# Attention inner loop on the tensor engine: width and placement of the probability-times-V products, and repeated score products

A Trainium2 kernel in raw Bass, reviewed for correctness before it was run.

## The reference

~~~python
import numpy as np
import jax
import jax.numpy as jnp
def _softmax(x, axis=-1):
    return jax.nn.softmax(x, axis=axis)
def _gelu(x):
    return jax.nn.gelu(x, approximate=True)
def _silu(x):
    return jax.nn.silu(x)
def _sigmoid(x):
    return jax.nn.sigmoid(x)
def _layernorm(x, axis=-1, eps=1e-05):
    m = jnp.mean(x, axis=axis, keepdims=True)
    v = jnp.var(x, axis=axis, keepdims=True)
    return (x - m) / jnp.sqrt(v + eps)
def _scatter_add(tgt, idx, src, axis=0):
    return tgt.at[idx].add(src)
def _segment_sum(src, seg, n):
    return jax.ops.segment_sum(src, seg, n)
kernel_name = 'mk_audio_tower_d1_tok_aud1d768_r4_f2a7bf'
def setup_inputs(seed: int=0):
    np.random.seed(seed)
    _w = jnp.asarray
    def _rec_inputs():
        import jax
        import jax.numpy as jnp
        _rk = jax.random.key(seed)
        x = -6.41493e-05 + 1.00002 * jax.random.normal(jax.random.fold_in(_rk, 1), (16, 120000), jnp.float32)
        return x
    x = _rec_inputs()
    def _L0_tok_setup():
        import jax, jax.numpy as jnp
        import numpy as np
        import math
        SR = 4000
        FRAME_LEN = 100
        FRAME_STEP = 160
        N_FILTERS = 40
        N_MFCC = 13
        EMBED = 192
        BATCH = 64
        AUDIO_LEN = 40000
        N_FFT_BINS = FRAME_LEN // 2 + 1
        def _mel_filterbank():
            low_mel = 2595.0 * math.log10(1.0 + 0.0 / 700.0)
            high_mel = 2595.0 * math.log10(1.0 + SR // 2 / 700.0)
            mel_points = np.linspace(low_mel, high_mel, N_FILTERS + 2)
            hz_points = 700.0 * (10.0 ** (mel_points / 2595.0) - 1.0)
            bin_points = np.floor((FRAME_LEN + 1) * hz_points / SR)
            filt = np.zeros((N_FILTERS, N_FFT_BINS), dtype=np.float32)
            for i in range(1, N_FILTERS + 1):
                l, c, r = (bin_points[i - 1], bin_points[i], bin_points[i + 1])
                for j in range(int(l), int(c)):
                    filt[i - 1, j] = (j - l) / (c - l)
                for j in range(int(c), int(r)):
                    filt[i - 1, j] = (r - j) / (r - c)
            return jnp.asarray(filt)
        def _dct_matrix():
            k = np.arange(N_MFCC)[:, None]
            j = np.arange(N_FILTERS)[None, :]
            m = np.cos(np.pi * k * (2 * j + 1) / (2 * N_FILTERS)) * math.sqrt(2.0 / N_FILTERS)
            return jnp.asarray(m.astype(np.float32))
        key = jax.random.key(seed)
        kx, kw = jax.random.split(key)
        x = jax.random.normal(kx, (BATCH, AUDIO_LEN), dtype=jnp.float32)
        bound = 1.0 / math.sqrt(N_MFCC)
        w_proj = jax.random.uniform(kw, (N_MFCC, EMBED), minval=-bound, maxval=bound, dtype=jnp.float32)
        b_proj = jnp.zeros((EMBED,), dtype=jnp.float32)
        return {'x': x, 'mel_filters': _mel_filterbank(), 'dct': _dct_matrix(), 'w_proj': w_proj, 'b_proj': b_proj}
    _L0_tok_all = _L0_tok_setup()
    _L0_tok_in = {k: v for k, v in _L0_tok_all.items() if k in ('mel_filters', 'dct', 'w_proj', 'b_proj')}
    del _L0_tok_all
    def _L0_attn_setup():
        import jax, jax.numpy as jnp
        import numpy as np
        NUM_HEADS = 12
        def _split_heads(x, N, S):
            return x.reshape(N, S, NUM_HEADS, -1).transpose(0, 2, 1, 3)
        key = jax.random.key(seed)
        ks = jax.random.split(key, 12)
        N, S, E, R, RM = (8, 256, 192, 96, 64)
        hd = E // NUM_HEADS
        s = 0.02
        return {'hidden_states': jax.random.normal(ks[0], (N, S, E), dtype=jnp.float32), 'U_Q': jax.random.normal(ks[1], (R, E), dtype=jnp.float32) * s, 'V_Q': jax.random.normal(ks[2], (E, R), dtype=jnp.float32) * s, 'U_K': jax.random.normal(ks[3], (R, E), dtype=jnp.float32) * s, 'V_K': jax.random.normal(ks[4], (E, R), dtype=jnp.float32) * s, 'U_V': jax.random.normal(ks[5], (R, E), dtype=jnp.float32) * s, 'V_V': jax.random.normal(ks[6], (E, R), dtype=jnp.float32) * s, 'bias_q': jax.random.normal(ks[7], (E,), dtype=jnp.float32) * s, 'bias_k': jax.random.normal(ks[8], (E,), dtype=jnp.float32) * s, 'bias_v': jax.random.normal(ks[9], (E,), dtype=jnp.float32) * s, 'M_U': jax.random.normal(ks[10], (hd, RM), dtype=jnp.float32) * 0.1, 'M_V': jax.random.normal(ks[11], (RM, hd), dtype=jnp.float32) * 0.1}
    _L0_attn_all = _L0_attn_setup()
    _L0_attn_in = {k: v for k, v in _L0_attn_all.items() if k in ('U_Q', 'V_Q', 'U_K', 'V_K', 'U_V', 'V_V', 'bias_q', 'bias_k', 'bias_v', 'M_U', 'M_V')}
    del _L0_attn_all
    def _L0_ffn_setup():
        import jax, jax.numpy as jnp
        import numpy as np
        B, S, D = (2, 256, 192)
        I = 96
        E = 8
        G = 4
        TOPK_GROUPS = 2
        K = 2
        ROUTE_SCALE = 1.0
        ALPHA, LIMIT = (1.702, 7.0)
        def swiglu(h):
            xg = jnp.minimum(h[..., ::2], LIMIT)
            xl = jnp.clip(h[..., 1::2], -LIMIT, LIMIT)
            return xg * jax.nn.sigmoid(ALPHA * xg) * (xl + 1.0)
        def gate(x, gate_w, gate_b):
            scores = jax.nn.softmax(jnp.einsum('td,ed->te', x, gate_w).astype(jnp.float32), axis=-1)
            original_scores = scores
            s = scores + gate_b
            T = x.shape[0]
            sg = s.reshape(T, G, E // G)
            group_scores = jnp.sum(jax.lax.top_k(sg, 2)[0], axis=-1)
            _, gidx = jax.lax.top_k(group_scores, TOPK_GROUPS)
            keep = jnp.any(jax.nn.one_hot(gidx, G, dtype=jnp.bool_), axis=1)
            sg = jnp.where(keep[:, :, None], sg, -jnp.inf)
            s = sg.reshape(T, E)
            _, idx = jax.lax.top_k(s, K)
            w = jnp.take_along_axis(original_scores, idx, axis=1) * ROUTE_SCALE
            return (w.astype(x.dtype), idx)
        def expert_ffn(x, W1, B1, W3, B3, W2, B2):
            h1 = jnp.einsum('td,edh->teh', x, W1) + B1
            h3 = jnp.einsum('td,edh->teh', x, W3) + B3
            g = swiglu(h1 * h3)
            return jnp.einsum('tei,eid->ted', g, W2) + B2
        def shared_ffn(x, Ws1, Bs1, Ws3, Bs3, Ws2, Bs2):
            h = (x @ Ws1 + Bs1) * (x @ Ws3 + Bs3)
            return swiglu(h) @ Ws2 + Bs2
        key = jax.random.key(seed)
        ks = jax.random.split(key, 16)
        sc = 0.02
        inp = {'x': jax.random.normal(ks[0], (B, S, D), jnp.float32), 'gate_w': jax.random.normal(ks[1], (E, D), jnp.float32) * sc, 'gate_b': jax.random.normal(ks[2], (E,), jnp.float32) * sc, 'W1': jax.random.normal(ks[3], (E, D, 2 * I), jnp.float32) * sc, 'B1': jax.random.normal(ks[4], (E, 2 * I), jnp.float32) * sc, 'W3': jax.random.normal(ks[5], (E, D, 2 * I), jnp.float32) * sc, 'B3': jax.random.normal(ks[6], (E, 2 * I), jnp.float32) * sc, 'W2': jax.random.normal(ks[7], (E, I, D), jnp.float32) * sc, 'B2': jax.random.normal(ks[8], (E, D), jnp.float32) * sc, 'Ws1': jax.random.normal(ks[9], (D, 2 * I), jnp.float32) * sc, 'Bs1': jax.random.normal(ks[10], (2 * I,), jnp.float32) * sc, 'Ws3': jax.random.normal(ks[11], (D, 2 * I), jnp.float32) * sc, 'Bs3': jax.random.normal(ks[12], (2 * I,), jnp.float32) * sc, 'Ws2': jax.random.normal(ks[13], (I, D), jnp.float32) * sc, 'Bs2': jax.random.normal(ks[14], (D,), jnp.float32) * sc}
        return inp
    _L0_ffn_all = _L0_ffn_setup()
    _L0_ffn_in = {k: v for k, v in _L0_ffn_all.items() if k in ('gate_w', 'gate_b', 'W1', 'B1', 'W3', 'B3', 'W2', 'B2', 'Ws1', 'Bs1', 'Ws3', 'Bs3', 'Ws2', 'Bs2')}
    del _L0_ffn_all
    return {'x': x, 'L0_tok_mel_filters': _L0_tok_in['mel_filters'], 'L0_tok_dct': _L0_tok_in['dct'], 'L0_tok_w_proj': _L0_tok_in['w_proj'], 'L0_tok_b_proj': _L0_tok_in['b_proj'], 'L0_attn_U_Q': _L0_attn_in['U_Q'], 'L0_attn_V_Q': _L0_attn_in['V_Q'], 'L0_attn_U_K': _L0_attn_in['U_K'], 'L0_attn_V_K': _L0_attn_in['V_K'], 'L0_attn_U_V': _L0_attn_in['U_V'], 'L0_attn_V_V': _L0_attn_in['V_V'], 'L0_attn_bias_q': _L0_attn_in['bias_q'], 'L0_attn_bias_k': _L0_attn_in['bias_k'], 'L0_attn_bias_v': _L0_attn_in['bias_v'], 'L0_attn_M_U': _L0_attn_in['M_U'], 'L0_attn_M_V': _L0_attn_in['M_V'], 'L0_ffn_gate_w': _L0_ffn_in['gate_w'], 'L0_ffn_gate_b': _L0_ffn_in['gate_b'], 'L0_ffn_W1': _L0_ffn_in['W1'], 'L0_ffn_B1': _L0_ffn_in['B1'], 'L0_ffn_W3': _L0_ffn_in['W3'], 'L0_ffn_B3': _L0_ffn_in['B3'], 'L0_ffn_W2': _L0_ffn_in['W2'], 'L0_ffn_B2': _L0_ffn_in['B2'], 'L0_ffn_Ws1': _L0_ffn_in['Ws1'], 'L0_ffn_Bs1': _L0_ffn_in['Bs1'], 'L0_ffn_Ws3': _L0_ffn_in['Ws3'], 'L0_ffn_Bs3': _L0_ffn_in['Bs3'], 'L0_ffn_Ws2': _L0_ffn_in['Ws2'], 'L0_ffn_Bs2': _L0_ffn_in['Bs2']}
def reference(x, L0_tok_mel_filters, L0_tok_dct, L0_tok_w_proj, L0_tok_b_proj, L0_attn_U_Q, L0_attn_V_Q, L0_attn_U_K, L0_attn_V_K, L0_attn_U_V, L0_attn_V_V, L0_attn_bias_q, L0_attn_bias_k, L0_attn_bias_v, L0_attn_M_U, L0_attn_M_V, L0_ffn_gate_w, L0_ffn_gate_b, L0_ffn_W1, L0_ffn_B1, L0_ffn_W3, L0_ffn_B3, L0_ffn_W2, L0_ffn_B2, L0_ffn_Ws1, L0_ffn_Bs1, L0_ffn_Ws3, L0_ffn_Bs3, L0_ffn_Ws2, L0_ffn_Bs2):
    import jax
    import jax.numpy as jnp
    def _L0_tok_ref(x, mel_filters, dct, w_proj, b_proj):
        import jax, jax.numpy as jnp
        import numpy as np
        import math
        SR = 4000
        FRAME_LEN = 100
        FRAME_STEP = 160
        N_FILTERS = 40
        N_MFCC = 13
        EMBED = 192
        BATCH = 64
        AUDIO_LEN = 40000
        N_FFT_BINS = FRAME_LEN // 2 + 1
        def _mel_filterbank():
            low_mel = 2595.0 * math.log10(1.0 + 0.0 / 700.0)
            high_mel = 2595.0 * math.log10(1.0 + SR // 2 / 700.0)
            mel_points = np.linspace(low_mel, high_mel, N_FILTERS + 2)
            hz_points = 700.0 * (10.0 ** (mel_points / 2595.0) - 1.0)
            bin_points = np.floor((FRAME_LEN + 1) * hz_points / SR)
            filt = np.zeros((N_FILTERS, N_FFT_BINS), dtype=np.float32)
            for i in range(1, N_FILTERS + 1):
                l, c, r = (bin_points[i - 1], bin_points[i], bin_points[i + 1])
                for j in range(int(l), int(c)):
                    filt[i - 1, j] = (j - l) / (c - l)
                for j in range(int(c), int(r)):
                    filt[i - 1, j] = (r - j) / (r - c)
            return jnp.asarray(filt)
        def _dct_matrix():
            k = np.arange(N_MFCC)[:, None]
            j = np.arange(N_FILTERS)[None, :]
            m = np.cos(np.pi * k * (2 * j + 1) / (2 * N_FILTERS)) * math.sqrt(2.0 / N_FILTERS)
            return jnp.asarray(m.astype(np.float32))
        B, T = x.shape
        n_frames = 1 + (T - FRAME_LEN) // FRAME_STEP
        idx = jnp.arange(n_frames)[:, None] * FRAME_STEP + jnp.arange(FRAME_LEN)[None, :]
        frames = x[:, idx]
        window = 0.54 - 0.46 * jnp.cos(2.0 * jnp.pi * jnp.arange(FRAME_LEN, dtype=jnp.float32) / (FRAME_LEN - 1))
        windowed = frames * window
        fft = jnp.fft.rfft(windowed, axis=-1)
        power = fft.real ** 2 + fft.imag ** 2
        mel_energies = jnp.einsum('bnf,mf->bnm', power, mel_filters)
        log_energies = jnp.log(mel_energies + 1e-06)
        mfcc = jnp.einsum('bnm,km->bnk', log_energies, dct)
        out = mfcc @ w_proj + b_proj
        return out
    def _L0_attn_ref(hidden_states, U_Q, V_Q, U_K, V_K, U_V, V_V, bias_q, bias_k, bias_v, M_U, M_V):
        import jax, jax.numpy as jnp
        import numpy as np
        NUM_HEADS = 12
        def _split_heads(x, N, S):
            return x.reshape(N, S, NUM_HEADS, -1).transpose(0, 2, 1, 3)
        N, S, E = hidden_states.shape
        hd = E // NUM_HEADS
        scale = 1.0 / jnp.sqrt(jnp.asarray(hd, hidden_states.dtype))
        q = hidden_states @ V_Q @ U_Q + bias_q
        k = hidden_states @ V_K @ U_K + bias_k
        v = hidden_states @ V_V @ U_V + bias_v
        q = _split_heads(q, N, S)
        k = _split_heads(k, N, S)
        v = _split_heads(v, N, S)
        qm = jnp.einsum('bhsd,dr->bhsr', q, M_U)
        km = jnp.einsum('rd,bhtd->bhrt', M_V, k)
        attn = jnp.einsum('bhsr,bhrt->bhst', qm, km) * scale
        attn = jax.nn.softmax(attn, axis=-1)
        out = jnp.einsum('bhst,bhtd->bhsd', attn, v)
        out = out.transpose(0, 2, 1, 3).reshape(N, S, E)
        return out
    def _L0_ffn_ref(x, gate_w, gate_b, W1, B1, W3, B3, W2, B2, Ws1, Bs1, Ws3, Bs3, Ws2, Bs2):
        import jax, jax.numpy as jnp
        import numpy as np
        B, S, D = (2, 256, 192)
        I = 96
        E = 8
        G = 4
        TOPK_GROUPS = 2
        K = 2
        ROUTE_SCALE = 1.0
        ALPHA, LIMIT = (1.702, 7.0)
        def swiglu(h):
            xg = jnp.minimum(h[..., ::2], LIMIT)
            xl = jnp.clip(h[..., 1::2], -LIMIT, LIMIT)
            return xg * jax.nn.sigmoid(ALPHA * xg) * (xl + 1.0)
        def gate(x, gate_w, gate_b):
            scores = jax.nn.softmax(jnp.einsum('td,ed->te', x, gate_w).astype(jnp.float32), axis=-1)
            original_scores = scores
            s = scores + gate_b
            T = x.shape[0]
            sg = s.reshape(T, G, E // G)
            group_scores = jnp.sum(jax.lax.top_k(sg, 2)[0], axis=-1)
            _, gidx = jax.lax.top_k(group_scores, TOPK_GROUPS)
            keep = jnp.any(jax.nn.one_hot(gidx, G, dtype=jnp.bool_), axis=1)
            sg = jnp.where(keep[:, :, None], sg, -jnp.inf)
            s = sg.reshape(T, E)
            _, idx = jax.lax.top_k(s, K)
            w = jnp.take_along_axis(original_scores, idx, axis=1) * ROUTE_SCALE
            return (w.astype(x.dtype), idx)
        def expert_ffn(x, W1, B1, W3, B3, W2, B2):
            h1 = jnp.einsum('td,edh->teh', x, W1) + B1
            h3 = jnp.einsum('td,edh->teh', x, W3) + B3
            g = swiglu(h1 * h3)
            return jnp.einsum('tei,eid->ted', g, W2) + B2
        def shared_ffn(x, Ws1, Bs1, Ws3, Bs3, Ws2, Bs2):
            h = (x @ Ws1 + Bs1) * (x @ Ws3 + Bs3)
            return swiglu(h) @ Ws2 + Bs2
        inp_shape = x.shape
        xt = x.reshape(-1, D)
        w, idx = gate(xt, gate_w, gate_b)
        combine = jnp.einsum('tk,tke->te', w, jax.nn.one_hot(idx, E, dtype=w.dtype))
        per_expert = expert_ffn(xt, W1, B1, W3, B3, W2, B2)
        routed = jnp.einsum('ted,te->td', per_expert, combine)
        out = routed + shared_ffn(xt, Ws1, Bs1, Ws3, Bs3, Ws2, Bs2)
        return out.reshape(inp_shape)
    h = _L0_tok_ref(x, L0_tok_mel_filters, L0_tok_dct, L0_tok_w_proj, L0_tok_b_proj)
    h = h + _L0_attn_ref(_layernorm(h, axis=-1), L0_attn_U_Q, L0_attn_V_Q, L0_attn_U_K, L0_attn_V_K, L0_attn_U_V, L0_attn_V_V, L0_attn_bias_q, L0_attn_bias_k, L0_attn_bias_v, L0_attn_M_U, L0_attn_M_V)
    h = h + _L0_ffn_ref(_layernorm(h, axis=-1), L0_ffn_gate_w, L0_ffn_gate_b, L0_ffn_W1, L0_ffn_B1, L0_ffn_W3, L0_ffn_B3, L0_ffn_W2, L0_ffn_B2, L0_ffn_Ws1, L0_ffn_Bs1, L0_ffn_Ws3, L0_ffn_Bs3, L0_ffn_Ws2, L0_ffn_Bs2)
    return h
_drawn_inputs = setup_inputs
def setup_inputs(seed=0):
    import zlib
    import numpy as np
    out = dict(_drawn_inputs(seed))
    spreads = {'L0_tok_b_proj': (0.0, 0.333)}
    factors = {'L0_attn_U_Q': 8.0,
     'L0_attn_V_Q': 8.0,
     'L0_attn_U_K': 8.0,
     'L0_attn_V_K': 8.0,
     'L0_attn_U_V': 4.494,
     'L0_attn_V_V': 4.145,
     'L0_attn_bias_q': 8.0,
     'L0_attn_bias_v': 8.0,
     'L0_attn_M_U': 8.0,
     'L0_attn_M_V': 8.0,
     'L0_ffn_gate_w': 8.0,
     'L0_ffn_gate_b': 200.0,
     'L0_ffn_W1': 8.0,
     'L0_ffn_B1': 8.0,
     'L0_ffn_W3': 8.0,
     'L0_ffn_B3': 8.0,
     'L0_ffn_W2': 8.0,
     'L0_ffn_B2': 59.602,
     'L0_ffn_Ws1': 8.0,
     'L0_ffn_Bs1': 8.0,
     'L0_ffn_Ws3': 8.0,
     'L0_ffn_Bs3': 8.0,
     'L0_ffn_Ws2': 8.0,
     'L0_ffn_Bs2': 59.436,
     'L0_attn_bias_k': 64.0}
    for name, (base, spread) in spreads.items():
        noise = np.random.default_rng([zlib.crc32(name.encode()), seed]).standard_normal(out[name].shape)
        drawn = base * np.exp(spread * noise) if base else spread * noise
        out[name] = jnp.asarray(drawn.astype(out[name].dtype))
    for name, factor in factors.items():
        out[name] = (out[name] * factor).astype(out[name].dtype)
    return out
~~~

## The kernel before

This version passed the check below.

Parts that the change does not touch are left out, as marked.

~~~python
import concourse.bass as bass
from concourse import mybir
from contextlib import ExitStack
import itertools
B, T = 16, 120000
FRAME, STEP = 100, 160
NF = 1 + (T - FRAME) // STEP
BINS = FRAME // 2 + 1
NMEL, NMFCC = 40, 13
E, R, RM = 192, 96, 64
H, D = 12, 16
HG, G3 = 4, 3
TP, J = 125, 6
HC = 375
NX, I = 8, 96
NE1 = NX + 1
NFF = NE1 * I
CH = (NFF + 127) // 128
U = 2 * CH
ALPHA, LIMIT, EPS = 1.702, 7.0, 1e-5
XS = 1024.0
QPARTS = (0, 0, 1)
KPARTS = (0, 1, 0)
SLOTS = len(QPARTS)
KROWS = SLOTS * D
MROWS = 2
HP = HG // 2
MSCALE = 32768.0
TILES = HG * J
LEAD = TILES + 8
NPAIR = B * G3 * TILES
PV_COLS = ((0, 188), (188, 375), (375, 563), (563, 750))
PV_FROM = HG + 1
PV_LAST = range(len(PV_COLS) * (J - 1), len(PV_COLS) * J)
TURN_O = 3
MT_AT = 18
NPRE, NPREP = 9, 4
PRE_AFTER = {2: (0, 1), 6: (2,), 8: (3,), 10: (4,), 12: (5,), 14: (6,), 16: (7,), 19: (8,)}
PRE_RESTS = {k + 1: tiles[0] - 2 for k, tiles in PRE_AFTER.items() if 2 <= tiles[0] < 6}
PREP_AFTER = {14: (0, 1), 18: (2,), 20: (3,)}
def schedule(prep=False, pre=None, a_tiles=TILES):
    tiles = []
    for k in range(TILES):
        tiles.append(("A", k) if k < a_tiles else ("M", k) if k == MT_AT and a_tiles > 15 else None)
        tiles.append(("B", k))
        if prep:
            tiles += [("F", i) for i in PREP_AFTER.get(k, ())]
        if pre is not None:
            tiles += [("P", i, pre) for i in PRE_AFTER.get(k, ())]
    return tiles + [None] * (-len(tiles) % 3)
def first_schedule():
    tiles = [("P", i, 0) for i in range(NPRE)]
    tiles += [("P", i, 1) for i in range(NPRE)]
    tiles += [("A", n - LEAD) for n in range(LEAD)] + [None]
    assert len(tiles) % 3 == 0
    return tiles
class Chain:
    def __init__(self, eng, sem, per):
        self.eng, self.sem, self.k, self.per, self.m = eng, sem, 0, per, 0
    def begin(self, m):
        self.m, self.k = m, 0
    def link(self, ins):
        self.k += 1
        ins.then_inc(self.sem, 1)
        self.eng.wait_ge(self.sem, self.per * self.m + self.k)
    def end(self):
        assert self.per == self.k, (self.per, self.k)
def build(nc, x, melT, dct, w_proj, b_proj, vqT, uqh, vkT, uk, vvT, uv, bqh, bk, bv, muT, mv, gwT, gb,
          w1, b1, w3, b3, w2, b2, dft, ident, tri4, tri8, sel, out):
    fp32, bf16, fp16, i32 = mybir.dt.float32, mybir.dt.bfloat16, mybir.dt.float16, mybir.dt.int32
    ALU, ACT, AX = mybir.AluOpType, mybir.ActivationFunctionType, mybir.AxisListType
    ctx = ExitStack()
    with ctx:
        def sb(name, shape, dt):
            return ctx.enter_context(nc.sbuf_tensor(name, shape, dt))
        def sem(name):
            return ctx.enter_context(nc.semaphore(name))
        h0_dram = nc.dram_tensor("h0_scratch", (B, TP, J * E), fp32, kind="Internal").ap()
        qk_dram = nc.dram_tensor("qk_scratch", (B, 2, 2, E, NF), fp16, kind="Internal").ap()
        v_dram = nc.dram_tensor("v_scratch", (B, TP, J * H * 32), fp32, kind="Internal").ap()
        idf = sb("idf", [128, 128], fp32)
        idh = sb("idh", [128, 128], fp16)
        big = sb("big", [128, 2 * HG * NF], fp32)
        probs = big[0:TP, :].rearrange("p (s h c) -> p s h c", s=2, h=HG)
        frames = big[0:TP, 0:4 * J * FRAME].rearrange("p (q j s) -> p q j s", q=4, j=J)
        o_ = 4 * J * FRAME
        frT = big[0:FRAME, o_:o_ + NF]
        power = big[0:FRAME, o_ + NF:o_ + 2 * NF]
        logm = big[0:64, o_ + 2 * NF:o_ + 3 * NF]
        h0t = sb("h0t", [TP, 2, J * E], fp32)
        hA = h0t[:, 0, :].rearrange("p (j e) -> p j e", j=J)
        hB = h0t[:, 1, :].rearrange("p (j e) -> p j e", j=J)
        hn1 = sb("hn1", [TP, J, 256], fp32)
        hP = hn1[:, :, 0:E]
        hn2 = sb("hn2", [TP, J, 256], fp32)
        qs = sb("qs", [128, G3, HP * NF], fp16)
        ks = sb("ks", [128, G3, HP * NF], fp16)
        parts = sb("parts", [128, 4, 2, NF], fp16)
        rest = sb("rest", [128, 2, NF], fp32)
        xA = sb("xA", [128, NF], fp32)
        xB = sb("xB", [128, NF], fp32)
        V = sb("V", [TP, G3, J, HG, 32], fp32)
        vtmp = sb("vtmp", [TP, J, H, 32], fp32)
        OT = sb("OT", [128, NF], fp32)
        x2Ah = sb("x2Ah", [128, NF], fp16)
        x2Al = sb("x2Al", [128, NF], fp16)
        x2B = sb("x2B", [128, NF], fp16)
        wAh = sb("wAh", [128, 2, 2 * NFF], fp16)
        wAl = sb("wAl", [128, 2, 2 * NFF], fp16)
        wBh = sb("wBh", [128, 2, 2 * NFF], fp16)
        wBl = sb("wBl", [128, 2, 2 * NFF], fp16)
        gwh = sb("gwh", [128, 2, NX], fp16)
        gwl = sb("gwl", [128, 2, NX], fp16)
        w2s = sb("w2s", [128, CH, E], fp32)
        b2s = sb("b2s", [NE1, E], fp32)
        wq = sb("wq", [128, 2, E], fp32)
        wk = sb("wk", [128, 2, E], fp32)
        wv = sb("wv", [128, 2, E], fp32)
        h1s = sb("h1s", [128, 2, 2, HC], fp32)
        hh = rest[:, 0, :].rearrange("p (n c) -> p n c", n=2)
        xg = sb("xg", [128, HC], fp32)
        xl = rest[:, 1, 0:HC]
        th = sb("th", [128, HC], fp32)
        ga = rest[:, 1, HC:NF]
        gt = sb("gt", [128, 2, HC], fp32)
        gg = sb("gg", [128, 3, HC], fp32)
        selb = sb("selb", [4 * NE1, CH * 128], bf16)
        cTb = sb("cTb", [4 * NE1, NF], bf16)
        cT = sb("cT", [NE1, NF], fp32)
        lT = sb("lT", [NX, NF], fp32)
        fb = sb("fb", [128, 6, 2 * CH], fp32)
        wmx = sb("wmx", [128, 12], fp32)
        wsc = sb("wsc", [128, 24], fp32)
        wst0 = sb("wst0", [128, 2 * NFF], fp32)
        wst1 = sb("wst1", [128, 2 * NFF], fp32)
        dfts = sb("dfts", [FRAME, FRAME], fp32)
        melS = sb("melS", [FRAME, NMEL], fp32)
        wc = sb("wc", [64, E], fp32)
        lneps = sb("lneps", [128, 1], fp32)
        neghalf = sb("neghalf", [TP, J], fp32)
        idle = sb("idle", [1, 64], fp32)
        negone = sb("negone", [TP, J], fp32)
        st = sb("st", [TP, J, 6], fp32)
# ... lines 144 to 147 left out
        rstd = sb("rstd", [TP, 2, J], fp32)
        negp = sb("negp", [TP, 2 * TILES], fp32)
        negm = sb("negm", [TP, TILES], fp32)
        mpart = sb("mpart", [TP, 3, TILES], fp16)
        mTs = sb("mTs", [2 * TILES, TP], fp16)
        rsum = sb("rsum", [TP, TILES], fp32)
        onrm = sb("onrm", [TP, TILES, D], fp32)
        lg = sb("lg", [TP, J, NX], fp32)
        sc = sb("sc", [TP, J, NX], fp32)
        sbia = sb("sbia", [TP, J, NX], fp32)
        rj = sb("rj", [TP, 4, J], fp32)
        r4 = sb("r4", [TP, 4, TILES], fp32)
        cmp1 = sb("cmp1", [TP, J, NX * NX], fp32)
        cmp2 = sb("cmp2", [TP, J, NX * NX], fp32)
# ... lines 162 to 185 left out
        ps = ctx.enter_context(nc.psum_tensor("ps", [128, 8, 512], fp32))
# ... lines 187 to 203 left out
        maxrows_loaded = [sem(f"maxrows_loaded{g}") for g in range(G3)]
        a_done, max_done, b_done, exp_done, pv_done = sem("a_done"), sem("max_done"), sem("b_done"), sem("exp_done"), sem("pv_done")
        mparts_ready, max_turned, mT_ready = sem("mparts_ready"), sem("max_turned"), sem("mT_ready")
        o_copied, o_turned, norm_done = sem("o_copied"), sem("o_turned"), sem("norm_done")
# ... lines 208 to 220 left out
        MUL, ADD, SUB, MAX, MIN = ALU.mult, ALU.add, ALU.subtract, ALU.max, ALU.min
# ... lines 222 to 237 left out
        def tile_read(tile, b, g):
# ... lines 239 to 241 left out
            if kind == "B":
                return exp_done, 72 * b + 24 * g + k + 1
            if kind == "M":
                return mT_ready, 3 * b + g + 2
# ... lines 246 to 251 left out
        PLAIN, FIRST = schedule(), first_schedule()
        SECTIONS = (schedule(prep=True), PLAIN, schedule(pre=2))
        LAST_A = 2 * TILES - LEAD
        def in_slot(tiles):
            return [(tile, p % 3) for p, tile in enumerate(tiles) if tile is not None]
        block = ctx.enter_context(nc.Block())
        @block.sync
        def _(sp):
# ... lines 260 to 306 left out
            def load_stacks(m, g):
                free_at = None if isinstance(m, int) and m == 0 else sp.snap(72 * m + 24 * g - 48)
                used_at = None if isinstance(m, int) and m == 0 else sp.snap(18 * m + 6 * g - 12)
                if g == 0:
                    sp.wait_ge(parts_stored, 64 * (m + 1))
                if free_at is not None:
                    sp.wait_ge(b_done, free_at)
                h0 = g * HG * D
                for i, (stack, order) in enumerate(((ks, KPARTS), (qs, QPARTS))):
                    for q in range(2):
                        for s, part in enumerate(order):
                            src = qk_dram[bass.ds(m, 1), 1 - i, part, h0:h0 + HG * D, :].rearrange("o (c r d) t -> (o r) d c t", r=2, d=D)[q]
                            dst = stack[64 * q + D * s:64 * q + D * s + D, g, :].rearrange("p (c t) -> p c t", c=HP)
                            sp.dma_start(dst, src).then_inc(stacks_loaded[g], 16)
                if g == 0:
                    sp.wait_ge(v_stored, 16 * (m + 1))
                if used_at is not None:
                    sp.wait_ge(pv_done, used_at)
                src = v_dram[bass.ds(m, 1)].rearrange("o p (j c) -> (o p) j c", j=J)[:, :, 128 * g:128 * g + 128]
                sp.dma_start(V[:, g].rearrange("p j h c -> p j (h c)"), src).then_inc(v_loaded[g], 16)
            def load_maxrows(m, g):
                sp.wait_ge(mT_ready, 3 * m + g + 1)
                for q in range(2):
                    for c in range(MROWS):
                        r0, n = TILES * c + HP * J * q, HP * J
                        dst = qs[64 * q + KROWS + c:64 * q + KROWS + c + 1, g, :].rearrange("o (r t) -> o r t", r=n)
                        sp.dma_start(dst, mTs[r0:r0 + n, :]).then_inc(maxrows_loaded[g], 16)
# ... lines 334 to 379 left out
        def _(pool):
# ... lines 381 to 401 left out
            P_ = nc.gpsimd
# ... lines 403 to 435 left out
            def ranks(s, n, tri, dst):
                L = chr_.link
# ... lines 438 to 449 left out
            def route(m):
                L = chr_.link
# ... lines 452 to 465 left out
                s24 = sbia[:].rearrange("p j (q t) -> p (j q) t", t=2)
                L(P_.tensor_tensor(s24, s24, r4[:, 1, :, None].broadcast_to([TP, TILES, 2]), op=MUL))
                L(P_.tensor_tensor(s24, s24, r4[:, 2, :, None].broadcast_to([TP, TILES, 2]), op=ADD))
                ranks(sbia[:], NX, t8, rank[:])
                take_wait()
# ... lines 471 to 520 left out
        def _(act):
# ... lines 522 to 543 left out
            def pre_tile(m, i, s):
                if i < 2:
# ... lines 546 to 549 left out
                    else:
                        nc.scalar.activation(halves(xB[0:65, :]), slot(s, 65), ACT.Copy).then_inc(xB_ready, 1)
                elif i < 6:
                    t = i - 2
                    rows = 128 if t % 2 == 0 else E - 128
# ... lines 555 to 593 left out
            def att(b, g, tiles, before=None, hold=False):
                for tile, s in in_slot(tiles):
# ... lines 596 to 607 left out
                    if tile[0] != "B":
                        continue
                    i, n, c = k // HG, k % HG // HP, k % HP
                    act.wait_ge(b_done, 72 * b + 24 * g + k + 1)
                    wait(act, pv_done, 18 * b + 6 * g + i - 1)
                    nc.scalar.activation(probs[:, i % 2, 2 * c:2 * c + 2, HC * n:HC * n + HC], slot(s, TP), ACT.Exp,
                                         scale=wsc[0:TP, 21:22]).then_inc(exp_done, 1)
                    if k == 1 and before is not None:
                        copy_outputs(*before)
                if not hold:
                    copy_outputs(b, g)
            def ffn(m, outputs=None, turn_at=1):
                for u in range(U):
# ... lines 621 to 628 left out
                    ins.then_inc(h1_copied, 1)
                    if u == 0 and outputs is not None:
                        copy_outputs(*outputs)
                    if u == turn_at:
# ... lines 633 to 663 left out
        def _(dve):
            V_ = nc.vector
# ... lines 666 to 720 left out
            def copy_h0(b, q, stored):
                dve.wait_ge(h0_done, b + 1)
                if stored is not None:
                    dve.wait_ge(h0_stored[q], stored)
                V_.tensor_copy(h0t[:, q, :].rearrange("p (n c) -> p n c", n=3), ps[0:TP, 4:7, 0:2 * E]).then_inc(h0_copied, 1)
# ... lines 726 to 788 left out
            def copy_mT(G, s, a, before):
                dve.wait_ge(max_turned, G + 1)
                if a is not None:
                    dve.wait_ge(a_done, a + 1)
                if before is not None:
                    dve.wait_ge(*before)
                V_.tensor_copy(mTs[:], ps[0:2 * TILES, 2 * s + 1, 384:384 + 63].bitcast(fp16)[:, 0:TP]).then_inc(mT_ready, 1)
            def norm(b, g, step):
                G = 3 * b + g
                o4 = ps[0:TP, 6:8, 0:128 * J // 2].rearrange("p n (q c) -> p n q c", q=TILES // 2)
                if step == 0:
                    chn.begin(G)
# ... lines 801 to 835 left out
            def att(b, g, tiles, pre=False):
                before = None if (isinstance(b, int) and b == 0 and g == 0) else (b, g - 1) if g > 0 else (b - 1, 2)
                for tile, s in in_slot(tiles):
# ... lines 839 to 842 left out
                    if kind == "A":
                        amax(72 * b + 24 * g + k + LEAD, s, (k + LEAD) % TILES)
                        if k == 15:
                            max_parts(3 * b + g + 1)
                    if kind == "F" and k == 3:
                        ffn_logits(b - 1, s)
                    if kind == "B":
                        if before is not None and k == 4:
                            norm(*before, 0)
                            norm(*before, 1)
# ... lines 853 to 857 left out
                        if pre and 6 <= k < 10:
                            pre_norm(b + 2, k - 6)
                        t = PRE_RESTS.get(k)
                        if ("P", 0, 2) in tiles and t is not None:
                            pre_rest(b + 2, t, dict(in_slot(tiles))[("P", t + 2, 2)])
            def swiglu(m, u):
# ... lines 864 to 911 left out
            for tile, s in in_slot(FIRST):
                kind, k = tile[0], tile[1]
                if kind == "A":
                    n = k + LEAD
                    if n == TILES + 2:
                        copy_mT(0, s, n, None)
                    amax(n, s, n % TILES)
                    if n == TILES - 1:
                        max_parts(0)
                if kind == "P" and 3 <= k < 7:
# ... lines 922 to 940 left out
        def _(pe):
# ... lines 942 to 947 left out
            def setup_product(n):
# ... lines 949 to 951 left out
                if n == 2:
                    ins = mm(b7(D, 0, D), muT_s, mv_s)
                elif n == 3:
                    for h in range(H):
                        ins = mm(b7(R, D * h, D * h + D), uqh_s[:, R * h:R * h + R], mm_s)
                elif n == 4:
                    for h in range(H):
                        ins = mm(b7(1, D * h, D * h + D), bqh_s[:, h:h + 1], mm_s)
                else:
                    l, r_ = ((vqT_s, uq2), (vkT_s, uk_s), (vvT_s, uv_s))[(n - 5) // 2]
                    ins = mm(b7(128, 0, E), l[:, 0:128], r_) if n % 2 == 1 else mm(b7(64, 0, E), l[:, 128:E], r_)
                ins.then_inc(setup_pe, 1)
            pe.wait_ge(setup_dve, 1)
            def halves(s, rows, l, r):
                for q in range(2):
                    ins = mm(slot(s, rows)[:, q, :], l, r[:, HC * q:HC * q + HC])
                return ins
            def turn_frames(b, q, loaded):
                pe.wait_ge(fr_loaded[q], loaded)
                if not (isinstance(b, int) and b == 0):
                    pe.wait_ge(power_ready, b)
                for j in range(J):
                    ins = nc.tensor.transpose(ps[0:FRAME, j // 3, TP * (j % 3):TP * (j % 3) + TP], frames[:, q, j, :], idf[0:TP, 0:TP])
                ins.then_inc(fr_turned, 1)
            def transform(b):
                pe.wait_ge(frT_ready, b + 1)
                halves(0, FRAME, dfts[:], frT).then_inc(dft_done, 1)
            def energies(b):
                pe.wait_ge(power_ready, b + 1)
                if not (isinstance(b, int) and b == 0):
                    pe.wait_ge(log_ready, b)
                halves(1, NMEL, melS[:], power).then_inc(mel_done, 1)
            def project(b):
                pe.wait_ge(log_ready, b + 1)
                if not (isinstance(b, int) and b == 0):
                    pe.wait_ge(h0_copied, b)
                for j in range(J):
                    ins = mm(ps[0:TP, 4 + j // 2, E * (j % 2):E * (j % 2) + E], logm[0:NMEL + 1, TP * j:TP * j + TP], wc[0:NMEL + 1, :])
                ins.then_inc(h0_done, 1)
            def token_step(b, q, loaded, setup=(None, None, None)):
                turn_frames(b + 1, q, loaded)
                if setup[0]:
                    setup_product(setup[0])
                energies(b)
                if setup[1]:
                    setup_product(setup[1])
                transform(b + 1)
                if setup[2]:
                    setup_product(setup[2])
                project(b)
            turn_frames(0, 0, 16)
            transform(0)
            for b in range(3):
                token_step(b, b + 1, 16, (3 * b + 2, 3 * b + 3, 3 * b + 4))
            for i in range(1, B // 4):
                for q in range(4):
                    token_step(4 * i + q - 1, q, 16 * i + 16)
            energies(B - 1)
            project(B - 1)
            pe.wait_ge(h0_copied, B)
            pe.wait_ge(setup_copied, 10)
            pe.wait_ge(qk_scaled, 2)
            def turn(src, c0, cols, s):
                for j in range(J):
                    ins = nc.tensor.transpose(ps[0:cols, 2 * s + j // 3, TP * (j % 3):TP * (j % 3) + TP], src[:, j, c0:c0 + cols], idf[0:TP, 0:TP])
                return ins
            def pre_tile(m, i, s):
                if i < 2:
                    if i == 0:
                        pe.wait_ge(ln1_ready, m + 1)
                    turn(hn1, 128 * i, (128, 65)[i], s).then_inc(x_turned, 1)
                elif i < 6:
                    w = (wq, wk)[(i - 2) // 2]
                    f0, rows = (0, 128) if i % 2 == 0 else (128, E - 128)
                    if i == 2:
                        pe.wait_ge(xA_ready, m + 1)
                        pe.wait_ge(xB_ready, m + 1)
                    for q in range(2):
                        mm(slot(s, rows)[:, q, :], w[:, 0, f0:f0 + rows], xA[:, HC * q:HC * q + HC], True, False)
                        ins = mm(slot(s, rows)[:, q, :], w[0:65, 1, f0:f0 + rows], xB[0:65, HC * q:HC * q + HC], False, True)
                    ins.then_inc(proj_done, 1)
                else:
                    for j in (2 * i - 12, 2 * i - 11):
                        o = ps[0:TP, 2 * s, E * (j % 2):E * (j % 2) + E]
                        mm(o, xA[:, TP * j:TP * j + TP], wv[:, 0, :], True, False)
                        ins = mm(o, xB[0:65, TP * j:TP * j + TP], wv[0:65, 1, :], False, True)
                    ins.then_inc(proj_done, 1)
            def prep_tile(m, i, s):
                if i < 2:
                    if i == 0:
                        pe.wait_ge(ln2_ready, m + 1)
                    turn(hn2, 128 * i, 128, s).then_inc(x2_turned, 1)
                elif i == 2:
                    pe.wait_ge(x2hi_ready, 2 * m + 2)
                    pe.wait_ge(x2lo_ready, 2 * m + 2)
                    for q in range(2):
                        t = slice(HC * q, HC * q + HC)
                        o = slot(s, NX)[:, q, :]
                        mm(o, gwh[:, 0, :], x2Ah[:, t], True, False)
                        mm(o, gwl[:, 0, :], x2Ah[:, t], False, False)
                        mm(o, gwh[:, 0, :], x2Al[:, t], False, False)
                        mm(o, gwh[:, 1, :], x2B[:, t], False, False)
                        ins = mm(o, gwl[:, 1, :], x2B[:, t], False, True)
                    ins.then_inc(gate_done, 1)
                else:
                    pe.wait_ge(gate_copied, m + 1)
                    for j in range(J):
                        ins = nc.tensor.transpose(ps[0:TP, 2 * s, NX * j:NX * j + NX], lT[:, TP * j:TP * j + TP], idf[0:NX, 0:NX])
                    ins.then_inc(gate_turned, 1)
            def a_tile(g, n, s):
                c, j, n2 = n // (2 * J), n % (2 * J) // 2, n % 2
                for q in range(2):
                    r = slice(64 * q, 64 * q + KROWS)
                    ins = mm(slot(s, TP)[:, q, :], qs[r, g, NF * c + TP * j:NF * c + TP * j + TP],
                             ks[r, g, NF * c + HC * n2:NF * c + HC * n2 + HC])
                ins.then_inc(a_done, 1)
            def b_tile(g, k, s):
                i, n, c = k // HG, k % HG // HP, k % HP
                for q in range(2):
                    r = slice(64 * q, 64 * q + KROWS + MROWS)
                    ins = mm(slot(s, TP)[:, q, :], ks[r, g, NF * c + TP * i:NF * c + TP * i + TP],
                             qs[r, g, NF * c + HC * n:NF * c + HC * n + HC])
                ins.then_inc(b_done, 1)
            def turn_maxima(G, s):
                pe.wait_ge(mparts_ready, G + 1)
                nc.tensor.transpose(ps[0:3 * TILES, 2 * s + 1, 384:384 + 63].bitcast(fp16)[:, 0:TP],
                                    mpart[:].rearrange("p c r -> p (c r)"), idh[0:TP, 0:TP]).then_inc(max_turned, 1)
            def pv(b, g, i, part):
                if part == 0:
                    pe.wait_ge(exp_done, 72 * b + 24 * g + 4 * i + 4)
                    if i == 0:
                        wait(pe, norm_done, 3 * b + g)
                        pe.wait_ge(v_loaded[g], 16 * (b + 1))
                c0, c1 = PV_COLS[part]
                q = c0 // HC
                for h in range(HG):
                    ins = mm(ps[32 * h:32 * h + 32, 6 + q, c0 - HC * q:c1 - HC * q], V[:, g, i, h, :], probs[:, i % 2, h, c0:c1],
                             i == 0 and c0 % HC == 0, i == J - 1 and c1 % HC == 0)
                if part == len(PV_COLS) - 1:
                    ins.then_inc(pv_done, 1)
            def turn_outputs(G):
                pe.wait_ge(o_copied, G + 1)
                for j in range(J):
                    ins = nc.tensor.transpose(ps[0:TP, 6 + j // 3, 128 * (j % 3):128 * (j % 3) + 128], OT[:, TP * j:TP * j + TP], idf[:])
                ins.then_inc(o_turned, 1)
            def slot_read(tiles, p, b, g, before):
                while p >= 3:
                    p -= 3
                    if tiles[p] is not None:
                        return wait(pe, *tile_read(tiles[p], b, g))
                if before is not None:
                    tiles, b, g = before
                    return slot_read(tiles, len(tiles) + p, b, g, None)
            def pv_parts(b, g, parts):
                for n in parts:
                    pv(b, g, n // len(PV_COLS), n % len(PV_COLS))
            def att(b, g, tiles, before, tail=None, pending=None, hold=False):
                first = isinstance(b, int) and b == 0 and g == 0
                for p, tile in enumerate(tiles):
                    if tile is None:
                        continue
                    kind, k, s = tile[0], tile[1], p % 3
                    slot_read(tiles, p, b, g, before)
                    if k == MT_AT and kind in "AM":
                        turn_maxima(3 * b + g + 1, s)
                    if kind == "A":
                        gn, n = (g + 1 + (k + 8) // TILES) % 3, (k + LEAD) % TILES
                        if n == 0:
                            pe.wait_ge(stacks_loaded[gn], 192 * (b + 1 + (1 if g + 2 > 2 else 0)))
                        a_tile(gn, n, s)
                    if kind == "P":
                        pre_tile(b + tile[2], k, s)
                    if kind == "F":
                        prep_tile(b - 1, k, s)
                    if kind == "B":
                        if k == 0:
                            pe.wait_ge(maxrows_loaded[g], 64 * (b + 1))
                        b_tile(g, k, s)
                        if k == TURN_O and not first:
                            turn_outputs(3 * b + g - 1)
                    if pending is not None and kind in "AB" and k < 2:
                        if ("A", k) in tiles:
                            pv_parts(*pending, (PV_LAST[2 * k + (kind == "B")],))
                        elif kind == "B":
                            pv_parts(*pending, PV_LAST[2 * k:2 * k + 2])
                    if kind == ("A" if ("A", k) in tiles else "B") and k > PV_FROM:
                        if k == PV_FROM + 1:
                            pv_parts(b, g, (0,))
                        pv_parts(b, g, (k - PV_FROM,))
                    if tail is not None and k == 0 and kind in "AB":
                        if ("A", 0) not in tiles:
                            ffn_tail(tail, 0)
                        ffn_tail(tail, 0 if kind == "A" else 1)
                pv_parts(b, g, range(TILES - PV_FROM, PV_LAST[0]))
                if not hold:
                    pv_parts(b, g, PV_LAST)
            def first_product(m, u, which, s):
                n, c = u // CH, u % CH
                rows = min(128, NFF - 128 * c)
                t = slice(HC * n, HC * n + HC)
                for q in range(2):
                    f = slice(NFF * q + 128 * c, NFF * q + 128 * c + rows)
                    o = slot(s, rows)[:, q, :]
                    mm(o, wAh[:, which, f], x2Ah[:, t], True, False)
                    mm(o, wAl[:, which, f], x2Ah[:, t], False, False)
                    mm(o, wAh[:, which, f], x2Al[:, t], False, False)
                    mm(o, wBh[:, which, f], x2B[:, t], False, False)
                    ins = mm(o, wBl[:, which, f], x2B[:, t], False, True)
                return ins
            def spread(m, u):
                n, c = u // CH, u % CH
                rows = min(128, NFF - 128 * c)
                if u == 0:
                    pe.wait_ge(combT_ready, m + 1)
                else:
                    pe.wait_ge(g_ready, U * m + u)
                mm(ps[0:rows, 4, 0:HC], selb[:, 128 * c:128 * c + rows], cTb[:, HC * n:HC * n + HC]).then_inc(comb_spread, 1)
            def second_product(m, u):
                n, c = u // CH, u % CH
                rows = min(128, NFF - 128 * c)
                if c == 0:
                    if n == 1:
                        pe.wait_ge(y_added, 2 * m + 1)
                    for jj in range(3):
                        t = slice(HC * n + TP * jj, HC * n + TP * jj + TP)
                        mm(ps[0:TP, 5 + jj, 0:E], cT[:, t], b2s[:], True, False)
                pe.wait_ge(g_ready, U * m + u + 1)
                for jj in range(3):
                    ins = mm(ps[0:TP, 5 + jj, 0:E], gg[0:rows, u % 3, TP * jj:TP * jj + TP], w2s[0:rows, c, :], False, c == CH - 1)
                ins.then_inc(w2_done, 1)
            def ffn(m, before=None, turn_at=1):
                for u in range(U):
                    if u > 0:
                        pe.wait_ge(h1_copied, U * m + u)
                    elif before is not None:
                        slot_read(before[0], len(before[0]), before[1], before[2], None)
                    first_product(m, u, 0, 0).then_inc(h1_done, 1)
                    if u == 0 and before is not None:
                        slot_read(before[0], len(before[0]) + 1, before[1], before[2], None)
                    if u == 1 and before is not None:
                        pe.wait_ge(o_copied, 3 * before[1] + before[2] + 1)
                    if u == turn_at:
                        pe.wait_ge(comb_ready, m + 1)
                        for j in range(J):
                            ins = nc.tensor.transpose(ps[0:72, 6 + j // 3, TP * (j % 3):TP * (j % 3) + TP], cw[:, j, :], idf[0:TP, 0:TP])
                        ins.then_inc(comb_turned, 1)
                    if u > 0:
                        pe.wait_ge(hh_ready, U * m + u)
                    first_product(m, u, 1, 1).then_inc(h3_done, 1)
                    if u == 0 and before is not None:
                        pv_parts(before[1], before[2], PV_LAST)
                    if u >= 2:
                        spread(m, u - 2)
                    if u >= 3:
                        second_product(m, u - 3)
            def ffn_tail(m, step):
                if step == 0:
                    spread(m, U - 2)
                    second_product(m, U - 3)
                else:
                    spread(m, U - 1)
                    second_product(m, U - 2)
                    second_product(m, U - 1)
                    pe.wait_ge(y_added, 2 * m + 2)
            def body(b, sections=SECTIONS, before=None):
                before0 = before if before is not None else (SECTIONS[2], b - 1, 2)
                first, last = isinstance(b, int) and b == 0, isinstance(b, int) and b == B - 1
                att(b, 0, sections[0], before0, pending=None if first else (b - 1, 2), hold=True)
                att(b, 1, sections[1], (sections[0], b, 0), pending=(b, 0), hold=not first)
                if first:
                    att(b, 2, sections[2], (sections[1], b, 1), hold=True)
                else:
                    ffn(b - 1, (sections[1], b, 1))
                    pe.wait_ge(h1_copied, U * b)
                    pe.wait_ge(hh_ready, U * b)
                    att(b, 2, sections[2], None, tail=b - 1, hold=not last)
            for p, tile in enumerate(FIRST):
                if tile is None:
                    continue
                slot_read(FIRST, p, 0, 0, None)
                if tile[0] == "P":
                    pre_tile(tile[2], tile[1], p % 3)
                else:
                    n = tile[1] + LEAD
                    if n % TILES == 0:
                        pe.wait_ge(stacks_loaded[n // TILES], 192)
                    if n == TILES + 2:
                        turn_maxima(0, p % 3)
                    a_tile(n // TILES, n % TILES, p % 3)
            body(0, (PLAIN, PLAIN, SECTIONS[2]), (FIRST, 0, 0))
            body(1)
            for b in range(2, B - 2):
                body(b)
            body(B - 2, (SECTIONS[0], PLAIN, PLAIN))
            body(B - 1, (SECTIONS[0], schedule(a_tiles=LAST_A), schedule(a_tiles=0)), (PLAIN, B - 2, 2))
            pe.wait_ge(exp_done, NPAIR)
            turn_outputs(3 * B - 1)
            pe.wait_ge(norm_done, 3 * B)
            for i in range(NPREP):
                prep_tile(B - 1, i, i % 3)
            pe.wait_ge(gate_read, B)
            ffn(B - 1, turn_at=2)
            ffn_tail(B - 1, 0)
            ffn_tail(B - 1, 1)
ROUTE_OPS = 34
def kernel(**inputs):
# ... lines 1258 to 1297 left out
    for name, v in arrays.items():
        v = np.ascontiguousarray(v)
        fed["in_" + name] = v
        aps[name] = nc.dram_tensor("in_" + name, v.shape, mybir.dt.from_np(v.dtype), kind="ExternalInput").ap()
    aps["out"] = nc.dram_tensor("out", (B, NF, E), mybir.dt.float32, kind="ExternalOutput").ap()
# ... lines 1303 to 1305 left out
~~~

## The change

The change halves the number of PV instructions by giving each one a full 375-column bank instead of half a bank. Each half can start as soon as the two exponentials it needs are finished. The PV products are spread evenly, one every second tile, with the last row group's two parts deferred into the next section. The score products for the row maxima are issued twice, so that the tensor engine stays busy enough to keep its fast clock.

~~~diff
--- before.py
+++ after.py
@@ -24,14 +24,16 @@
 SLOTS = len(QPARTS)
 KROWS = SLOTS * D
 MROWS = 2
 HP = HG // 2
+WARM_A, WARM_B = 2, 1
 MSCALE = 32768.0
 TILES = HG * J
 LEAD = TILES + 8
 NPAIR = B * G3 * TILES
-PV_COLS = ((0, 188), (188, 375), (375, 563), (563, 750))
-PV_FROM = HG + 1
+PV_COLS = ((0, 375), (375, 750))
+PV_AT = {2 * n + HG: (n,) for n in range(2 * J - 2)}
+PV_FIRST = {0: (2 * J - 2,), 1: (2 * J - 1,)}
 PV_LAST = range(len(PV_COLS) * (J - 1), len(PV_COLS) * J)
 TURN_O = 3
 MT_AT = 18
 NPRE, NPREP = 9, 4
@@ -1059,16 +1061,16 @@
                         ins = nc.tensor.transpose(ps[0:TP, 2 * s, NX * j:NX * j + NX], lT[:, TP * j:TP * j + TP], idf[0:NX, 0:NX])
                     ins.then_inc(gate_turned, 1)
             def a_tile(g, n, s):
                 c, j, n2 = n // (2 * J), n % (2 * J) // 2, n % 2
-                for q in range(2):
+                for q in WARM_A * (0, 1):
                     r = slice(64 * q, 64 * q + KROWS)
                     ins = mm(slot(s, TP)[:, q, :], qs[r, g, NF * c + TP * j:NF * c + TP * j + TP],
                              ks[r, g, NF * c + HC * n2:NF * c + HC * n2 + HC])
                 ins.then_inc(a_done, 1)
             def b_tile(g, k, s):
                 i, n, c = k // HG, k % HG // HP, k % HP
-                for q in range(2):
+                for q in WARM_B * (0, 1):
                     r = slice(64 * q, 64 * q + KROWS + MROWS)
                     ins = mm(slot(s, TP)[:, q, :], ks[r, g, NF * c + TP * i:NF * c + TP * i + TP],
                              qs[r, g, NF * c + HC * n:NF * c + HC * n + HC])
                 ins.then_inc(b_done, 1)
@@ -1076,10 +1078,10 @@
                 pe.wait_ge(mparts_ready, G + 1)
                 nc.tensor.transpose(ps[0:3 * TILES, 2 * s + 1, 384:384 + 63].bitcast(fp16)[:, 0:TP],
                                     mpart[:].rearrange("p c r -> p (c r)"), idh[0:TP, 0:TP]).then_inc(max_turned, 1)
             def pv(b, g, i, part):
+                pe.wait_ge(exp_done, 72 * b + 24 * g + 4 * i + 2 * part + 2)
                 if part == 0:
-                    pe.wait_ge(exp_done, 72 * b + 24 * g + 4 * i + 4)
                     if i == 0:
                         wait(pe, norm_done, 3 * b + g)
                         pe.wait_ge(v_loaded[g], 16 * (b + 1))
                 c0, c1 = PV_COLS[part]
@@ -1128,22 +1130,16 @@
                             pe.wait_ge(maxrows_loaded[g], 64 * (b + 1))
                         b_tile(g, k, s)
                         if k == TURN_O and not first:
                             turn_outputs(3 * b + g - 1)
-                    if pending is not None and kind in "AB" and k < 2:
-                        if ("A", k) in tiles:
-                            pv_parts(*pending, (PV_LAST[2 * k + (kind == "B")],))
-                        elif kind == "B":
-                            pv_parts(*pending, PV_LAST[2 * k:2 * k + 2])
-                    if kind == ("A" if ("A", k) in tiles else "B") and k > PV_FROM:
-                        if k == PV_FROM + 1:
-                            pv_parts(b, g, (0,))
-                        pv_parts(b, g, (k - PV_FROM,))
+                    if kind == ("A" if ("A", k) in tiles else "B"):
+                        if pending is not None:
+                            pv_parts(*pending, PV_FIRST.get(k, ()))
+                        pv_parts(b, g, PV_AT.get(k, ()))
                     if tail is not None and k == 0 and kind in "AB":
                         if ("A", 0) not in tiles:
                             ffn_tail(tail, 0)
                         ffn_tail(tail, 0 if kind == "A" else 1)
-                pv_parts(b, g, range(TILES - PV_FROM, PV_LAST[0]))
                 if not hold:
                     pv_parts(b, g, PV_LAST)
             def first_product(m, u, which, s):
                 n, c = u // CH, u % CH
~~~

## The check

The check is the build for the chip, then a run in the instruction-level simulator with its race detector on. The run must end, and the outputs must be finite and agree with the reference within bounds. The ways it can end:

A. it passes
B. a data race: two accesses to the same memory (SBUF, PSUM or DRAM) that nothing orders, a PSUM bank conflict among them
C. a semaphore race: a wait that different increments can meet, or an increment or clear that is not ordered with a wait and can change what the wait sees
D. deadlock or hang: instructions wait on each other for ever, whether the build finds the cycle, the simulator stops, or the run times out
E. NaN or inf turns up in an output or on the way
F. wrong values: finite, but they differ from the reference by more than the check allows
G. a read of memory that was never written or still holds another tile's data, or an access out of bounds
H. the build refuses the kernel: no space, an operand or instruction that the hardware rules do not allow, or a check of the builder such as low-precision accumulation
I. the chip stops the program with an error

## The review, before the run

**PV halves against the exponentials.** Tile `k` has `i, n, c = k // HG, k % HG // HP, k % HP`. Tiles 4i and 4i+1 therefore write columns 0:375 of heads 0–1 and 2–3, and tiles 4i+2 and 4i+3 write 375:750. Part 0 reads 0:375 of all four heads and waits for 4i+2 exponentials. Part 1 waits for 4i+4. Both follow from `4 * i + 2 * part + 2`.

New concurrency: part 0 may read while ACT writes the other column half of the same `probs` buffer. The bytes are disjoint, though interleaved head by head. Only a checker that used bounding boxes would object.

**Reuse of `probs`.** Exponentials of group i wait for `18 * b + 6 * g + i - 1` on `pv_done`, which means group i-2 is finished. `pv_done` still rises once per group, on part 1 (`len(PV_COLS) - 1`). That gives six per section, which also matches the V reload threshold `18 * m + 6 * g - 12`.

**Placement and cycles.** `PV_AT` is {4:0, 6:1, …, 22:9}; parts 10 and 11 are deferred.
- Exponentials of group i ≥ 2 begin at tile 4i and need part 2i-3, which sits at k = 4i-2. That is always earlier in PE order.
- Group 0 needs the previous section's group 4 (part 9, k = 22).
- Group 1 needs the previous group 5 (part 11, k = 1).
- `copy_outputs` on ACT follows exponential 1. Part 11 is issued after A1, or after B1 when A is absent, and needs only older exponentials.

**Every part exactly once.** Parts 0–9 run in every section. The test `("A", k) in tiles` falls back to "B" for k ≥ 16 in the `LAST_A` = 16 section and throughout the `a_tiles=0` section. "P", "F" and "M" tiles never match. Parts 10 and 11 come from `pending`, from `ffn` at u = 0, or from the not-`hold` branch. For b = 0 (sections 0, 1, 2), for a middle b and for b = 15, each pair is issued once.

**PSUM banks 6 and 7.** The order is parts 10/11, `o_copied`, `turn_outputs` at B3, DVE norm, `norm_done`, then part 0. Part 0 carries the `norm_done` wait, and part 1 follows it on the same engine. Part 0 now sits right after A4; it used to follow A6.

DVE reaches `norm(*before, 0)` and `norm(*before, 1)` at ("B", 4), needing only A0–A4 and the turn at B3. PE has issued all of these. There is no cycle as long as `norm_done` rises in step 0 or 1. If it rose in a step placed at B5, DVE would need A5 while PE stood before it. The shown code calls both steps together at k = 4, and the semaphore guards the PSUM read, so step 1 is its likely place. The increment itself is in omitted lines. This is the place that deserves the least trust.

**Accumulation flags.** `c0 % HC` is now zero for both parts, so group 0 starts afresh in bank 6 and in bank 7, for each 32-partition head. Page "PSUM — Partial Sum Buffer" of the Trainium skill says that a starting matmul clears one bank over the quadrants it writes. There is one start per region, and later groups accumulate. The width of 375 fp32 fits a bank.

**Repeated score products.** `WARM_A * (0, 1)` is (0, 1, 0, 1). Assuming the usual start/stop defaults of `mm`, the second pass overwrites identical values. `a_done` rises once, on the last product, so DVE's maximum and `copy_mT` (which waits for `a_done`) read afterwards. Each row tile keeps its own bank. The maxima turn at columns 384:447 lies outside 0:375. The reads of `qs` rows 0–47 and 64–111 stay clear of the max-row loads.

**Stack reuse.** `load_stacks` waits on `b_done`, which comes after every A read of that group, repeated ones included.

**Numerics.** The addition order per output column is unchanged. `WARM_B` = 1 changes nothing.

**Names.** `PV_FROM` is gone, and every shown use was replaced.

Chances: A 76%, B 5%, C 1%, D 11%, E 1%, F 2%, G 1%, H 2%, I 1%.

Forecast: A

## The result

The version passed the check. It also gave the right result on a Trainium2 chip.

## Which parts matter

Each of these was run through the same check:

- the change without its part at lines 1080 to 1081 (from `if part == 0:`) of the kernel before: passed the check

## Why

The change keeps its order because the PV products moved to places where every PE instruction that their waits depend on has already been issued. The counts stay tied to one increment per group for `pv_done` and one per tile for `a_done`.

**Probabilities.** Tile `k` is split by `i, n, c = k // HG, k % HG // HP, k % HP`. Tiles 4i and 4i+1 therefore fill columns 0:375 of all four heads, and tiles 4i+2 and 4i+3 fill 375:750. The line `pe.wait_ge(exp_done, 72 * b + 24 * g + 4 * i + 2 * part + 2)` asks for 4i+2 exponentials before part 0 and 4i+4 before part 1. With `+ 1` in place of `+ 2`, part 11 as issued by `ffn` could read heads 2 and 3 while ACT still writes them; parts 0 to 9 would still be covered by the `slot_read` waits of the tiles before them (not run).

The change without this part, so with the old wait for 4i+4 under `if part == 0:`, also passed. That wait is stronger for part 0 and covers part 1 through PE order, since part 0 of a group is always issued first. The finer wait is thus not needed for correctness; it only allows an earlier start. The old wait closes no cycle either: part 2i sits at k = 4i+4 (part 10 after the section's last tile), after B(4i+3).

**Reuse of `probs`.** Exponentials of group i wait on `18 * b + 6 * g + i - 1`.
- For i of 2 or more this needs part 2i-3, which `PV_AT` places at k = 4i-2, two tiles before the first of those exponentials.
- Group 0 needs part 9 of the previous section, at k = 22.
- Group 1 starts at k = 4 and needs part 11, which `PV_FIRST` places at k = 1, or which `ffn` or the `if not hold` branch issues earlier.

**Banks 6 and 7.** In PE order the tile B3 is followed by `turn_outputs(3 * b + g - 1)`. After that come A4 (B4 in the section without A tiles) and part 0, which holds `wait(pe, norm_done, 3 * b + g)`. DVE starts `norm(*before, 0)` and `norm(*before, 1)` at ("B", 4). By then, in the lines shown, it has needed from PE the A tiles up to A4 and the turn at B3, all of which stand before the PE wait.

A key one smaller (`2 * n + HG - 1`) would put part 0 after A3 and before B3. PE would then wait for `norm_done` while the turn that norm reads still stood behind it in PE's own order: a deadlock (not run). The line that raises `norm_done` is left out above. The passing runs show that it rises without needing A5.

**Each part once.** `PV_AT` gives parts 0 to 9 in every section. Parts 10 and 11 come from `pending`, from `ffn` at u = 0, or from `if not hold`. The `hold` and `pending` arguments in `body` pair up for the first, middle and last trips. `pv_done` rises once per group because part 1 is `len(PV_COLS) - 1`.

**Accumulation.** Both new parts satisfy `c0 % HC == 0`, so group 0 starts afresh in each bank for each 32-partition head. The Trainium skill, page "PSUM — Partial Sum Buffer", limits a start's clearing to one bank and the quadrants written, so the heads do not disturb each other. Each output column still adds its groups in the same order.

**Repeated score products.** `WARM_A * (0, 1)` is (0, 1, 0, 1). Provided that `mm`'s defaults start and stop a group, which lines left out above would show, the second pass writes the same values again. `a_done` is attached to the last product, so no reader starts between the passes. An increment inside the loop would raise it four times per tile and let the waits on it pass early (not run).

The evidence does not settle whether the repeated products or the new spacing make the kernel faster; no timing is shown.

## On a chip

The right result on a Trainium2 chip is reported, so the values are settled for that run. A simulator pass alone leaves open what real timing does to PSUM bank sharing and whether the repeated products hold the tensor engine's fast clock. The first rests on the PSUM skill page's account of collisions, the second on the TensorE page's account of the clock gate; no timing is shown.

## The review in hindsight

The forecast of A was right. The deciding step was the trace of part 0 in its new place: "DVE reaches `norm(*before, 0)` and `norm(*before, 1)` at ("B", 4), needing only A0–A4 and the turn at B3." That ruled out, as far as the shown lines go, the likeliest cycle the move could have made. The review also said openly that the increment of `norm_done` is in lines left out.

The mapping of tiles to column halves settled the finer `exp_done` wait. The arithmetic that places part 2i-3 at k = 4i-2 settled the reuse of `probs`. Its check that every part is issued once, including the fallback to "B" tiles, covered the slip most likely in a rewrite of the placement table.

The review did not ask whether the finer wait mattered to correctness. The run with that part left out shows that it did not. This is no error in the review.

## What to carry to other kernels

When products are moved earlier in one engine's order, list every semaphore they wait on and check that each instruction of that engine on which its increment depends, also through other engines, stands before the new place. When a table decides where the parts are issued, count each part once over the first, middle and last trips, including the parts handed over to the next section. When a wait is split by halves, map each producer tile to the bytes it fills; the older and stronger wait passed here too, so it is a form to compare against, once it is checked that the stronger wait closes no cycle.
